# A starting count on four loop semaphores of a fused attention, layer-norm and quantised-FFN kernel

A Trainium2 kernel in raw Bass, reviewed for correctness before it was run.

## The reference

~~~python
import numpy as np
import jax
import jax.numpy as jnp
def _softmax(x, axis=-1):
    return jax.nn.softmax(x, axis=axis)
def _gelu(x):
    return jax.nn.gelu(x, approximate=True)
def _silu(x):
    return jax.nn.silu(x)
def _sigmoid(x):
    return jax.nn.sigmoid(x)
def _layernorm(x, axis=-1, eps=1e-05):
    m = jnp.mean(x, axis=axis, keepdims=True)
    v = jnp.var(x, axis=axis, keepdims=True)
    return (x - m) / jnp.sqrt(v + eps)
def _scatter_add(tgt, idx, src, axis=0):
    return tgt.at[idx].add(src)
def _segment_sum(src, seg, n):
    return jax.ops.segment_sum(src, seg, n)
kernel_name = 'mk_seq_postln_d1_jaxref_r8_5db0ee'
def setup_inputs(seed: int=0):
    np.random.seed(seed)
    _w = jnp.asarray
    def _L0_attn_setup():
        import jax, jax.numpy as jnp
        import numpy as np
        NUM_HEAD = 16
        D_Q = 64
        D_KV = 64
        ROPE_BASE = 10000.0
        def _cos_sin(seq_len, dim):
            pos = jnp.arange(seq_len, dtype=jnp.float32)[:, None]
            ids = jnp.arange(dim // 2, dtype=jnp.float32)
            theta = ROPE_BASE ** (-2.0 * ids) / (dim // 2)
            r = pos * theta[None, :]
            return (jnp.cos(r), jnp.sin(r))
        def _rope(x, cos, sin):
            b, s, d = x.shape
            xv = x.reshape(b, s, d // 2, 2)
            x0, x1 = (xv[..., 0], xv[..., 1])
            out = jnp.stack([x0 * cos - x1 * sin, x1 * cos + x0 * sin], axis=-1)
            return out.reshape(b, s, d)
        key = jax.random.key(seed)
        ks = jax.random.split(key, 10)
        d_model, d_q, d_kv = (128, D_Q, D_KV)
        b, s = (2, 256)
        w = lambda k, i, o: jax.random.normal(k, (i, o), dtype=jnp.float32) * 0.02
        return {'x': jax.random.normal(ks[0], (b, s, d_model), dtype=jnp.float32), 'Wd_q_w': w(ks[1], d_model, d_q), 'Wd_q_b': jnp.zeros((d_q,), jnp.float32), 'Wu_q_w': w(ks[2], d_q, d_model), 'Wu_q_b': jnp.zeros((d_model,), jnp.float32), 'Wq_r_w': w(ks[3], d_q, d_model), 'Wq_r_b': jnp.zeros((d_model,), jnp.float32), 'Wk_r_w': w(ks[4], d_model, d_model), 'Wk_r_b': jnp.zeros((d_model,), jnp.float32), 'Wd_kv_w': w(ks[5], d_model, d_kv), 'Wd_kv_b': jnp.zeros((d_kv,), jnp.float32), 'Wu_k_w': w(ks[6], d_kv, d_model), 'Wu_k_b': jnp.zeros((d_model,), jnp.float32), 'Wu_v_w': w(ks[7], d_kv, d_model), 'Wu_v_b': jnp.zeros((d_model,), jnp.float32), 'Wo_w': w(ks[8], d_model, d_model), 'Wo_b': jnp.zeros((d_model,), jnp.float32)}
    _L0_attn_in = _L0_attn_setup()
    def _L0_ffn_setup():
        import jax, jax.numpy as jnp
        import numpy as np
        BLOCK_SIZE = 32
        FP6_E2M3_MAX = 7.5
        def _build_fp6_e2m3_grid():
            vals = set()
            for bits in range(64):
                s = bits >> 5 & 1
                e = bits >> 3 & 3
                m = bits & 7
                v = m / 8.0 if e == 0 else (1.0 + m / 8.0) * 2.0 ** (e - 1)
                vals.add(-v if s else v)
            return np.array(sorted(vals), dtype=np.float32)
        _GRID = jnp.asarray(_build_fp6_e2m3_grid())
        def _nearest_on_grid(x, grid):
            idx = jnp.clip(jnp.searchsorted(grid, x), 0, grid.shape[0] - 1)
            idx_lo = jnp.maximum(idx - 1, 0)
            v_hi = grid[idx]
            v_lo = grid[idx_lo]
            return jnp.where(jnp.abs(x - v_lo) <= jnp.abs(x - v_hi), v_lo, v_hi)
        def _mx_quantize(t, eps=1e-30):
            rows, K = t.shape
            blocks = t.reshape(rows, K // BLOCK_SIZE, BLOCK_SIZE)
            scales = jnp.maximum(jnp.max(jnp.abs(blocks), axis=-1) / FP6_E2M3_MAX, eps)
            q = _nearest_on_grid(blocks / scales[..., None], _GRID)
            return (q, scales)
        key = jax.random.key(seed)
        k1, k2, k3 = jax.random.split(key, 3)
        x = jax.random.normal(k1, (8, 1024, 128), dtype=jnp.float32)
        weight = jax.random.normal(k2, (128, 128), dtype=jnp.float32) * 0.02
        bias = jax.random.normal(k3, (128,), dtype=jnp.float32) * 0.02
        return {'x': x, 'weight': weight, 'bias': bias}
    _L0_ffn_in = _L0_ffn_setup()
    _d = {'L0_attn_x': _L0_attn_in['x'], 'L0_attn_Wd_q_w': _L0_attn_in['Wd_q_w'], 'L0_attn_Wd_q_b': _L0_attn_in['Wd_q_b'], 'L0_attn_Wu_q_w': _L0_attn_in['Wu_q_w'], 'L0_attn_Wu_q_b': _L0_attn_in['Wu_q_b'], 'L0_attn_Wq_r_w': _L0_attn_in['Wq_r_w'], 'L0_attn_Wq_r_b': _L0_attn_in['Wq_r_b'], 'L0_attn_Wk_r_w': _L0_attn_in['Wk_r_w'], 'L0_attn_Wk_r_b': _L0_attn_in['Wk_r_b'], 'L0_attn_Wd_kv_w': _L0_attn_in['Wd_kv_w'], 'L0_attn_Wd_kv_b': _L0_attn_in['Wd_kv_b'], 'L0_attn_Wu_k_w': _L0_attn_in['Wu_k_w'], 'L0_attn_Wu_k_b': _L0_attn_in['Wu_k_b'], 'L0_attn_Wu_v_w': _L0_attn_in['Wu_v_w'], 'L0_attn_Wu_v_b': _L0_attn_in['Wu_v_b'], 'L0_attn_Wo_w': _L0_attn_in['Wo_w'], 'L0_attn_Wo_b': _L0_attn_in['Wo_b'], 'L0_ffn_weight': _L0_ffn_in['weight'], 'L0_ffn_bias': _L0_ffn_in['bias']}
    _x0 = _d['L0_attn_x']
    _d['L0_attn_x'] = jax.random.normal(jax.random.fold_in(jax.random.key(seed), 1), (1, 2048, 128), dtype=_x0.dtype)
    del _x0
    return _d
def reference(L0_attn_x, L0_attn_Wd_q_w, L0_attn_Wd_q_b, L0_attn_Wu_q_w, L0_attn_Wu_q_b, L0_attn_Wq_r_w, L0_attn_Wq_r_b, L0_attn_Wk_r_w, L0_attn_Wk_r_b, L0_attn_Wd_kv_w, L0_attn_Wd_kv_b, L0_attn_Wu_k_w, L0_attn_Wu_k_b, L0_attn_Wu_v_w, L0_attn_Wu_v_b, L0_attn_Wo_w, L0_attn_Wo_b, L0_ffn_weight, L0_ffn_bias):
    def _L0_attn_ref(x, Wd_q_w, Wd_q_b, Wu_q_w, Wu_q_b, Wq_r_w, Wq_r_b, Wk_r_w, Wk_r_b, Wd_kv_w, Wd_kv_b, Wu_k_w, Wu_k_b, Wu_v_w, Wu_v_b, Wo_w, Wo_b):
        import jax, jax.numpy as jnp
        import numpy as np
        NUM_HEAD = 16
        D_Q = 64
        D_KV = 64
        ROPE_BASE = 10000.0
        def _cos_sin(seq_len, dim):
            pos = jnp.arange(seq_len, dtype=jnp.float32)[:, None]
            ids = jnp.arange(dim // 2, dtype=jnp.float32)
            theta = ROPE_BASE ** (-2.0 * ids) / (dim // 2)
            r = pos * theta[None, :]
            return (jnp.cos(r), jnp.sin(r))
        def _rope(x, cos, sin):
            b, s, d = x.shape
            xv = x.reshape(b, s, d // 2, 2)
            x0, x1 = (xv[..., 0], xv[..., 1])
            out = jnp.stack([x0 * cos - x1 * sin, x1 * cos + x0 * sin], axis=-1)
            return out.reshape(b, s, d)
        b, s, d_model = x.shape
        h = NUM_HEAD
        hd = d_model // h
        scale = jnp.sqrt(jnp.float32(h + D_KV + D_Q))
        def heads(t):
            return t.reshape(b, s, h, hd).transpose(0, 2, 1, 3)
        cos, sin = _cos_sin(s, d_model)
        ct_q = x @ Wd_q_w + Wd_q_b
        qt_c = heads(ct_q @ Wu_q_w + Wu_q_b)
        qt_r = heads(_rope(ct_q @ Wq_r_w + Wq_r_b, cos, sin))
        query = qt_c + qt_r
        ct_kv = x @ Wd_kv_w + Wd_kv_b
        kt_c = heads(ct_kv @ Wu_k_w + Wu_k_b)
        kt_r = heads(_rope(x @ Wk_r_w + Wk_r_b, cos, sin))
        key = kt_c + kt_r
        value = heads(ct_kv @ Wu_v_w + Wu_v_b)
        attn = jnp.einsum('bhqd,bhkd->bhqk', query, key) / scale
        attn = jax.nn.softmax(attn, axis=-1)
        out = jnp.einsum('bhqk,bhkd->bhqd', attn, value)
        out = out.transpose(0, 2, 1, 3).reshape(b, s, d_model)
        return out @ Wo_w + Wo_b
    def _L0_ffn_ref(x, weight, bias):
        import jax, jax.numpy as jnp
        import numpy as np
        BLOCK_SIZE = 32
        FP6_E2M3_MAX = 7.5
        def _build_fp6_e2m3_grid():
            vals = set()
            for bits in range(64):
                s = bits >> 5 & 1
                e = bits >> 3 & 3
                m = bits & 7
                v = m / 8.0 if e == 0 else (1.0 + m / 8.0) * 2.0 ** (e - 1)
                vals.add(-v if s else v)
            return np.array(sorted(vals), dtype=np.float32)
        _GRID = jnp.asarray(_build_fp6_e2m3_grid())
        def _nearest_on_grid(x, grid):
            idx = jnp.clip(jnp.searchsorted(grid, x), 0, grid.shape[0] - 1)
            idx_lo = jnp.maximum(idx - 1, 0)
            v_hi = grid[idx]
            v_lo = grid[idx_lo]
            return jnp.where(jnp.abs(x - v_lo) <= jnp.abs(x - v_hi), v_lo, v_hi)
        def _mx_quantize(t, eps=1e-30):
            rows, K = t.shape
            blocks = t.reshape(rows, K // BLOCK_SIZE, BLOCK_SIZE)
            scales = jnp.maximum(jnp.max(jnp.abs(blocks), axis=-1) / FP6_E2M3_MAX, eps)
            q = _nearest_on_grid(blocks / scales[..., None], _GRID)
            return (q, scales)
        batch_shape = x.shape[:-1]
        in_features = x.shape[-1]
        x2 = x.astype(jnp.float32).reshape(-1, in_features)
        w2 = weight.astype(jnp.float32)
        xq, xs = _mx_quantize(x2)
        wq, ws = _mx_quantize(w2)
        xd = (xq * xs[..., None]).reshape(x2.shape)
        wd = (wq * ws[..., None]).reshape(w2.shape)
        out = xd @ wd.T + bias
        return out.reshape(*batch_shape, -1)
    x = L0_attn_x
    x = _layernorm(x + _L0_attn_ref(x, L0_attn_Wd_q_w, L0_attn_Wd_q_b, L0_attn_Wu_q_w, L0_attn_Wu_q_b, L0_attn_Wq_r_w, L0_attn_Wq_r_b, L0_attn_Wk_r_w, L0_attn_Wk_r_b, L0_attn_Wd_kv_w, L0_attn_Wd_kv_b, L0_attn_Wu_k_w, L0_attn_Wu_k_b, L0_attn_Wu_v_w, L0_attn_Wu_v_b, L0_attn_Wo_w, L0_attn_Wo_b), axis=-1)
    x = _layernorm(x + _L0_ffn_ref(x, L0_ffn_weight, L0_ffn_bias), axis=-1)
    return x
_drawn_inputs = setup_inputs
def setup_inputs(seed=0):
    import zlib
    import numpy as np
    out = dict(_drawn_inputs(seed))
    spreads = {'L0_attn_Wd_q_b': (0.0, 0.8),
     'L0_attn_Wu_q_b': (0.0, 0.8),
     'L0_attn_Wq_r_b': (0.0, 0.8),
     'L0_attn_Wk_r_b': (0.0, 0.8),
     'L0_attn_Wd_kv_b': (0.0, 0.8),
     'L0_attn_Wu_k_b': (0.0, 0.8),
     'L0_attn_Wu_v_b': (0.0, 0.346),
     'L0_attn_Wo_b': (0.0, 0.1)}
    factors = {'L0_attn_Wd_q_w': 8.0,
     'L0_attn_Wu_q_w': 8.0,
     'L0_attn_Wq_r_w': 8.0,
     'L0_attn_Wk_r_w': 8.0,
     'L0_attn_Wd_kv_w': 8.0,
     'L0_attn_Wu_k_w': 8.0,
     'L0_attn_Wu_v_w': 8.0,
     'L0_ffn_bias': 2.949}
    for name, (base, spread) in spreads.items():
        noise = np.random.default_rng([zlib.crc32(name.encode()), seed]).standard_normal(out[name].shape)
        drawn = base * np.exp(spread * noise) if base else spread * noise
        out[name] = jnp.asarray(drawn.astype(out[name].dtype))
    for name, factor in factors.items():
        out[name] = (out[name] * factor).astype(out[name].dtype)
    return out
~~~

## The kernel before

This version passed the check below.

~~~python
from contextlib import ExitStack
import numpy as np
import concourse.bass as bass
from concourse import mybir
ALU = mybir.AluOpType
ACT = mybir.ActivationFunctionType
AX = mybir.AxisListType
F32 = mybir.dt.float32
BF16 = mybir.dt.bfloat16
U32 = mybir.dt.uint32
I32 = mybir.dt.int32
P = 128
S = 2048
D = 128
H = 16
HD = D // H
DL = 64
QC = 512
NC = S // QC
QT = QC // P
KC = S // QC
HQ = 4
NQ = H // HQ
KB = S // P
NPART = 3
KROWS = NPART * NPART * HD
MROWS = NPART
VW = 32
STEPS = NQ * KB
LEAD = 5
FILLS = STEPS * HQ
RING = 3
BLK = 32
NB = D // BLK
FP6_MAX = 7.5
EPS_Q = 1e-30
EPS_LN = 1e-5
INV_TEMP = 1.0 / float(np.sqrt(H + DL + DL))
E0, R0, PVB, MISC = 0, RING, 2 * RING, 2 * RING + 1
FIRST_FILLS = HQ * (KB + LEAD)
MISC_STEP = {"out0": 1, "oT": 4, "wo": 7, "max0": 12, "out1": 17, "max1": 28, "out2": 33, "xT": 36, "ffn": 39,
             "max2": 44, "out3": 49, "max3": 60}
MISC_USE = {name: n for n, name in enumerate(MISC_STEP)}
MISC_FIRST = 2
MISC_N = len(MISC_STEP)
QUANT_STEPS = 13
NEWTON = 12
RSQRT_MAGIC = float(0x5F3759DF)
NORM_GAP = 3
CHAIN_STEPS = NQ + 4 + 4 + 2 + 4 + (QUANT_STEPS - 1) + 4 + 4 + 2
TAIL_USE = {"out0": 0, "oT": 1, "wo": 2, "xT": 3, "ffn": 4}
def misc_before(c, name):
    if isinstance(c, int) and c == NC:
        return MISC_FIRST + MISC_N * NC - 1 + TAIL_USE[name]
    return MISC_FIRST + MISC_N * c + MISC_USE[name]
def prev_fills(n):
    return n - RING + 1 if n >= RING else 0
def tiles(ap):
    return ap.rearrange("p (t d) -> p t d", t=QT)
def spread(col, n):
    return col.unsqueeze(2).to_broadcast([P, n, BLK])
class Chain:
    def __init__(self, eng, semaphore, first=0):
        self.eng, self.sem, self.base, self.k = eng, semaphore, first, 0
    def did(self, ins):
        ins.then_inc(self.sem, 1)
        self.k += 1
    def need(self):
        self.eng.wait_ge(self.sem, self.base + self.k)
def build(nc, xT, x_rows, w_down, w_latent, w_kr, bias_cols, wv_bias, wo, wo_bias, w_ffn, ffn_bias,
          cosT, sinT, ones_rows, ident_in, out):
    nc.disable_value_cache = True
    q_parts = nc.dram_tensor("q_parts", (NPART, P, S), BF16, kind="Internal").ap()
    k_parts = nc.dram_tensor("k_parts", (NPART, P, S), BF16, kind="Internal").ap()
    with ExitStack() as ctx:
        def sb(name, shape, dt):
            return ctx.enter_context(nc.sbuf_tensor(name, shape, dt))
        def sem(name):
            return ctx.enter_context(nc.semaphore(name))
        KS = sb("KS", [P, H, S], BF16)
        QS = sb("QS", [P, NQ, HQ, QC], BF16)
        VS = sb("VS", [P, KB, H, VW], F32)
        probs = sb("probs", [P, 2, HQ, QC], F32)
        xT_sb = sb("xT_sb", [P, S], F32)
        lat = sb("lat", [P, S], F32)
        wd_sb = sb("wd_sb", [P, P], F32)
        wl_sb = sb("wl_sb", [P, 3, P], F32)
        wkr_sb = sb("wkr_sb", [P, 2, P], F32)
        bc_sb = sb("bc_sb", [P, 7], F32)
        bv_sb = sb("bv_sb", [P, P], F32)
        wo_sb = sb("wo_sb", [P, P], F32)
        brow_sb = sb("brow_sb", [1, 2, P], F32)
        wf_sb = sb("wf_sb", [P, P], F32)
        wfT = sb("wfT", [P, P], F32)
        ident = sb("ident", [P, P], F32)
        identb = sb("identb", [P, P], BF16)
        ones_row = sb("ones_row", [1, P], F32)
        work = sb("work", [P, 11, QC], F32)
        kq_bf = sb("kq_bf", [P, 2, NPART, QC], BF16)
        pmax = sb("pmax", [P, 2, HQ * QT, KC], F32)
        negm = sb("negm", [P, HQ * QT], F32)
        negr = sb("negr", [P, HQ * QT], F32)
        mparts = sb("mparts", [P, P], BF16)
        mT = sb("mT", [P, P], BF16)
        rowsum_inv = sb("rowsum_inv", [P, QT, HQ], F32)
        stats = sb("stats", [P, QT, 6], F32)
        mv = sb("mv", [P, QT, 2], F32)
        rstd = sb("rstd", [P, QT], F32)
        var_eps = sb("var_eps", [P, QT], F32)
        neg_half = sb("neg_half", [P, QT], F32)
        nt = sb("nt", [P, QT], F32)
        three_halves = sb("three_halves", [P, QT], F32)
        zeros = sb("zeros", [P, HQ * QT], F32)
        blkmax = sb("blkmax", [P, QT * NB], F32)
        blkscale = sb("blkscale", [P, QT * NB], F32)
        blkinv = sb("blkinv", [P, QT * NB], F32)
        cos_sb = probs[:, 0, :, :].rearrange("p a b -> p (a b)")
        sin_sb = probs[:, 1, :, :].rearrange("p a b -> p (a b)")
        outT, o_rows, oT2, xres, r1, x1, qt_buf, qe_buf, qr_buf, xd, y = [work[:, i, :] for i in range(11)]
        xdT = oT2
        ps = ctx.enter_context(nc.psum_tensor("ps", [P, 8, QC], F32))
        w_loaded = sem("w_loaded")
        late_loaded = sem("late_loaded")
        x_loaded = sem("x_loaded")
        consts_set = sem("consts_set")
        lat_full = sem("lat_full")
        lat_ready = sem("lat_ready")
        proj_full = sem("proj_full")
        proj_used = sem("proj_used")
        rope_step = sem("rope_step")
        qk_ready = sem("qk_ready")
        part1 = sem("part1")
        rest1 = sem("rest1")
        part2 = sem("part2")
        part3 = sem("part3")
        stored = [sem(f"stored{i}") for i in range(2)]
        v_full = sem("v_full")
        v_ready = sem("v_ready")
        wq_ready = sem("wq_ready")
        k_loaded = [sem(f"k_loaded{i}") for i in range(NQ)]
        q_loaded = [sem(f"q_loaded{i}") for i in range(NQ)]
        max_loaded = [sem(f"max_loaded{i}") for i in range(NQ)]
        e_full = sem("e_full")
        e_used = sem("e_used")
        r_full = sem("r_full")
        r_used = sem("r_used")
        pv_done = sem("pv_done")
        out_evac = sem("out_evac")
        neg_ready = sem("neg_ready")
        m_split = sem("m_split")
        misc_full = sem("misc_full")
        misc_used = sem("misc_used")
        dve_step = sem("dve_step")
        guess_ready = sem("guess_ready")
        newton_step = sem("newton_step")
        xd_ready = sem("xd_ready")
        xres_loaded = sem("xres_loaded")
        y_ready = sem("y_ready")
        y_stored = sem("y_stored")
        def bank(i):
            return ps[:, i, :]
        misc_bf = ps[:, MISC, :].bitcast(BF16)[:, 0:P]
        sums = ps[:, MISC, :].rearrange("p (t i w) -> p t i w", t=QT, i=HQ)
        k_src = k_parts.rearrange("i (d h) s -> i d h s", d=HD)
        q_src = q_parts.rearrange("i (d h) s -> (i d) h s", d=HD)
        with nc.Block() as block:
            @block.sync
            def _(sp):
                for dst, src in ((wd_sb[:], w_down), (bc_sb[:], bias_cols), (wkr_sb[:], w_kr), (wl_sb[:], w_latent)):
                    sp.dma_start(dst, src).then_inc(w_loaded, 16)
                for s in range(NC):
                    cols = slice(s * QC, (s + 1) * QC)
                    sp.dma_start(xT_sb[:, cols], xT[:, cols]).then_inc(x_loaded, 16)
                for dst, src in ((wf_sb[:], w_ffn), (cos_sb, cosT), (sin_sb, sinT), (ident[:], ident_in),
                                 (bv_sb[:], wv_bias.partition_broadcast(P)), (wo_sb[:], wo),
                                 (brow_sb[:, 0, :], wo_bias), (brow_sb[:, 1, :], ffn_bias)):
                    sp.dma_start(dst, src).then_inc(late_loaded, 16)
                for quad in range(NQ):
                    sp.dma_start(KS[KROWS:KROWS + MROWS, quad * HQ:(quad + 1) * HQ, :],
                                 ones_rows).then_inc(k_loaded[quad], 16)
                def load_q(chunk, quad):
                    for i in range(NPART):
                        src = q_src[:, quad * HQ:(quad + 1) * HQ, bass.ds(chunk * QC, QC)]
                        sp.dma_start(QS[i * NPART * HD:(i + 1) * NPART * HD, quad, :, :],
                                     src).then_inc(q_loaded[quad], 16)
                def load_k(quad):
                    for i in range(NPART):
                        for j in range(NPART):
                            t = i * NPART + j
                            sp.dma_start(KS[t * HD:(t + 1) * HD, quad * HQ:(quad + 1) * HQ, :],
                                         k_src[i, :, quad * HQ:(quad + 1) * HQ, :]).then_inc(k_loaded[quad], 16)
                for n in range(2 * NC):
                    s = n % NC
                    dst = (k_parts if n < NC else q_parts)[:, :, s * QC:(s + 1) * QC].rearrange("i p s -> p i s")
                    sp.wait_ge(part3, n + 1)
                    sp.dma_start(dst, kq_bf[:, n % 2, :, :]).then_inc(stored[n % 2], 16)
                    if n == NC - 1:
                        for b in range(2):
                            sp.wait_ge(stored[b], 16 * NC // 2)
                        load_k(0)
                    if n == NC:
                        sp.wait_ge(stored[0], 16 * (NC // 2 + 1))
                        load_q(0, 0)
                        load_k(1)
                        load_q(0, 1)
                for quad in range(2, NQ):
                    load_k(quad)
                    load_q(0, quad)
                sp.dma_start(tiles(xres), x_rows[0:QC, :].rearrange("(t p) d -> p t d", p=P)).then_inc(xres_loaded, 16)
                def store_max(quad, misc_uses):
                    sp.wait_ge(misc_used, misc_uses)
                    for i in range(NPART):
                        rows = mT[i * HQ * QT:(i + 1) * HQ * QT, :]
                        dst = QS[KROWS + i:KROWS + i + 1, quad, :, :].rearrange("p h (t q) -> p (h t) q", t=QT)
                        sp.dma_start(dst, rows).then_inc(max_loaded[quad], 16)
                store_max(0, MISC_FIRST)
                for b in range(2):
                    sp.wait_ge(stored[b], 16 * NC)
                def store_y(c):
                    sp.wait_ge(y_ready, QT * (c + 1))
                    dst = out[bass.ds(c * QC, QC), :].rearrange("(t p) d -> p t d", p=P)
                    sp.dma_start(dst, tiles(y)).then_inc(y_stored, 16)
                def chunk_steps(c, last):
                    for quad in range(NQ):
                        if not (last and quad == NQ - 1):
                            store_max((quad + 1) % NQ, misc_before(c, f"max{quad}") + 1)
                        if quad == 0:
                            src = x_rows[bass.ds(c * QC, QC), :].rearrange("(t p) d -> p t d", p=P)
                            sp.dma_start(tiles(xres), src).then_inc(xres_loaded, 16)
                        if not last:
                            sp.wait_ge(e_full, FILLS * c + KB * HQ * (quad + 1))
                            load_q(c + 1, quad)
                        if quad == 2:
                            store_y(c)
                with sp.Fori(0, NC - 1) as c:
                    chunk_steps(c, False)
                chunk_steps(NC - 1, True)
                store_y(NC)
                sp.wait_ge(y_stored, 16 * (NC + 1))
            @block.tensor
            def _(pe):
                pe.wait_ge(w_loaded, 16 * 4)
                pe.wait_ge(x_loaded, 16 * NC)
                for s in range(NC):
                    if s >= 2:
                        pe.wait_ge(lat_ready, s - 1)
                    pe.matmul(bank(PVB + s % 2), wd_sb[:], xT_sb[:, s * QC:(s + 1) * QC],
                              start=True, stop=True).then_inc(lat_full, 1)
                def project(n):
                    s = n % NC
                    cols = slice(s * QC, (s + 1) * QC)
                    b = RING * (n % 2)
                    if n >= 2:
                        pe.wait_ge(proj_used, n - 1)
                    pe.wait_ge(lat_ready, s + 1)
                    if n < NC:
                        pe.matmul(bank(b), wkr_sb[:, 0, :], xT_sb[:, cols], start=True, stop=True)
                        pe.matmul(bank(b + 1), wkr_sb[:, 1, :], xT_sb[:, cols], start=True, stop=True)
                        mm = pe.matmul(bank(b + 2), wl_sb[DL:P, 0, :], lat[DL:P, cols], start=True, stop=True)
                    else:
                        pe.matmul(bank(b), wl_sb[0:DL, 1, :], lat[0:DL, cols], start=True, stop=True)
                        pe.matmul(bank(b + 1), wl_sb[0:DL, 2, :], lat[0:DL, cols], start=True, stop=True)
                        mm = pe.matmul(bank(b + 2), wl_sb[0:DL, 0, :], lat[0:DL, cols], start=True, stop=True)
                    mm.then_inc(proj_full, 1)
                for n in range(NC + 1):
                    project(n)
                for g in range(KB // QT):
                    pe.wait_ge(lat_ready, NC)
                    if g >= 2:
                        pe.wait_ge(v_ready, g - 1)
                    for t in range(QT):
                        kb = g * QT + t
                        mm = pe.matmul(ps[:, PVB + g % 2, t * P:(t + 1) * P], lat[DL:P, kb * P:(kb + 1) * P],
                                       wl_sb[DL:P, 1, :], start=True, stop=True)
                    mm.then_inc(v_full, 1)
                for n in range(NC + 1, 2 * NC):
                    project(n)
                pe.wait_ge(v_ready, KB // QT)
                pe.wait_ge(wq_ready, 1)
                pe.transpose(ps[:, MISC, 0:P], wf_sb[:], ident[:]).then_inc(misc_full, 1)
                def max_fill(fill, quad, mstep, kc):
                    head, qt = divmod(mstep, QT)
                    pe.matmul(bank(R0 + fill % RING), QS[0:KROWS, quad, head, qt * P:(qt + 1) * P],
                              KS[0:KROWS, quad * HQ + head, kc * QC:(kc + 1) * QC],
                              start=True, stop=True).then_inc(r_full, 1)
                def max_parts(splits):
                    pe.wait_ge(m_split, splits)
                    pe.transpose(misc_bf, mparts[:], identb[:]).then_inc(misc_full, 1)
                pe.wait_ge(proj_used, 2 * NC)
                for m in range(KB + LEAD):
                    quad, mstep = divmod(m, KB)
                    if mstep == 0:
                        pe.wait_ge(k_loaded[quad], 16 * (NPART * NPART + 1))
                        pe.wait_ge(q_loaded[quad], 16 * NPART)
                    for kc in range(KC):
                        fill = m * KC + kc
                        if fill >= RING:
                            pe.wait_ge(r_used, fill - RING + 1)
                        max_fill(fill, quad, mstep, kc)
                    if m == KB + 1:
                        pe.wait_ge(misc_used, 1)
                        max_parts(4)
                for quad in range(2, NQ):
                    pe.wait_ge(k_loaded[quad], 16 * (NPART * NPART + 1))
                def misc_job(c, name, splits=None):
                    pe.wait_ge(misc_used, misc_before(c, name))
                    if name.startswith("max"):
                        max_parts(splits)
                    elif name.startswith("out"):
                        pe.wait_ge(out_evac, NQ * c + int(name[3]))
                        for t in range(QT):
                            mm = pe.transpose(ps[:, MISC, t * P:(t + 1) * P], outT[:, t * P:(t + 1) * P], ident[:])
                        mm.then_inc(misc_full, 1)
                    elif name in ("oT", "xT"):
                        if name == "xT":
                            pe.wait_ge(xd_ready, c + 1)
                        rows = o_rows if name == "oT" else xd
                        for t in range(QT):
                            mm = pe.transpose(ps[:, MISC, t * P:(t + 1) * P], rows[:, t * P:(t + 1) * P], ident[:])
                        mm.then_inc(misc_full, 1)
                    else:
                        lhs, rhs, bias = (oT2, wo_sb, 0) if name == "wo" else (xdT, wfT, 1)
                        for t in range(QT):
                            cols = slice(t * P, (t + 1) * P)
                            pe.matmul(ps[:, MISC, cols], ones_row[:], brow_sb[:, bias, :], start=True, stop=False)
                            mm = pe.matmul(ps[:, MISC, cols], lhs[:, cols], rhs[:], start=False, stop=True)
                        mm.then_inc(misc_full, 1)
                def product_v(c, j):
                    quad, kb = divmod(j, KB)
                    pe.wait_ge(e_used, FILLS * c + HQ * (j + 1))
                    if kb == 0:
                        pe.wait_ge(out_evac, NQ * c + quad)
                    for i in range(HQ):
                        mm = pe.matmul(ps[VW * i:VW * (i + 1), PVB, :], VS[:, kb, quad * HQ + i, :],
                                       probs[:, j % 2, i, :], start=(kb == 0), stop=(kb == KB - 1))
                    mm.then_inc(pv_done, 1)
                def chunk_steps(c, last):
                    for j in range(STEPS):
                        quad, kb = divmod(j, KB)
                        ahead, mstep = divmod(j + KB + LEAD, KB)
                        with_max = not last or ahead < NQ
                        if kb == 0:
                            pe.wait_ge(max_loaded[quad], 16 * NPART * (c + 1))
                        if with_max and mstep == 0:
                            pe.wait_ge(q_loaded[ahead % NQ], 16 * NPART * (c + 1 + ahead // NQ))
                        for i in range(HQ):
                            n = HQ * j + i
                            pe.wait_ge(e_used, FILLS * c + prev_fills(n))
                            pe.matmul(bank(E0 + n % RING), KS[0:KROWS + MROWS, quad * HQ + i, kb * P:(kb + 1) * P],
                                      QS[0:KROWS + MROWS, quad, i, :], start=True, stop=True).then_inc(e_full, 1)
                            if with_max:
                                pe.wait_ge(r_used, FIRST_FILLS + FILLS * c + prev_fills(n))
                                max_fill(n, ahead % NQ, mstep, i)
                        if j >= 1:
                            product_v(c, j - 1)
                        for name, step in MISC_STEP.items():
                            unit = int(name[3]) if name.startswith("max") else 0
                            if step == j and not (last and name.startswith("max") and unit == NQ - 1):
                                misc_job(c, name, 4 * (NQ * c + unit + 2))
                    product_v(c, STEPS - 1)
                pe.wait_ge(consts_set, 8)
                pe.wait_ge(v_ready, KB // QT)
                with pe.Fori(0, NC - 1) as c:
                    chunk_steps(c, False)
                chunk_steps(NC - 1, True)
                for name in TAIL_USE:
                    misc_job(NC, name)
            @block.scalar
            def _(act):
                act.wait_ge(w_loaded, 16 * 4)
                for s in range(NC):
                    act.wait_ge(lat_full, s + 1)
                    act.activation(lat[:, s * QC:(s + 1) * QC], bank(PVB + s % 2), ACT.Identity,
                                   bias=bc_sb[:, 0:1]).then_inc(lat_ready, 1)
                for n in range(2 * NC):
                    b = n % 2
                    act.wait_ge(qk_ready, n + 1)
                    if n >= 2:
                        act.wait_ge(stored[b], 16 * (n // 2))
                    act.copy(kq_bf[:, b, 0, :], work[:, 4 + b, :]).then_inc(part1, 1)
                    act.wait_ge(rest1, n + 1)
                    act.copy(kq_bf[:, b, 1, :], work[:, 6 + b, :]).then_inc(part2, 1)
                act.wait_ge(misc_full, 1)
                act.copy(wfT[:], ps[:, MISC, 0:P]).then_inc(misc_used, 1)
                act.wait_ge(misc_full, 2)
                act.copy(mT[:], misc_bf).then_inc(misc_used, 1)
                def evacuate(c, quad):
                    act.wait_ge(pv_done, STEPS * c + KB * (quad + 1))
                    act.wait_ge(misc_full, misc_before(c, f"out{quad}") + 1)
                    act.copy(outT, bank(PVB)).then_inc(out_evac, 1)
                def misc_out(c, name):
                    act.wait_ge(misc_full, misc_before(c, name) + 1)
                    if name.startswith("max"):
                        quad = int(name[3])
                        act.wait_ge(max_loaded[quad], 16 * NPART * (c + 1))
                        act.copy(mT[:], misc_bf).then_inc(misc_used, 1)
                    else:
                        act.copy(oT2 if name == "oT" else xdT, bank(MISC)).then_inc(misc_used, 1)
                def chunk_steps(c, last):
                    for j in range(STEPS):
                        quad, kb = divmod(j, KB)
                        act.wait_ge(pv_done, STEPS * c + max(j - 1, 0))
                        for i in range(HQ):
                            n = HQ * j + i
                            act.wait_ge(e_full, FILLS * c + n + 1)
                            act.activation(probs[:, j % 2, i, :], bank(E0 + n % RING), ACT.Exp,
                                           scale=INV_TEMP).then_inc(e_used, 1)
                        if kb == 0 and quad > 0:
                            evacuate(c, quad - 1)
                        for name, step in MISC_STEP.items():
                            if step + 1 == j and (name in ("oT", "xT") or name.startswith("max")):
                                if not (last and name == "max3"):
                                    misc_out(c, name)
                    evacuate(c, NQ - 1)
                act.wait_ge(proj_used, 2 * NC)
                act.wait_ge(consts_set, 8)
                with act.Fori(0, NC - 1) as c:
                    chunk_steps(c, False)
                chunk_steps(NC - 1, True)
                misc_out(NC, "oT")
                misc_out(NC, "xT")
            @block.vector
            def _(dve):
                def quantise_step(chain, k, x, t, e, r, d, q, n, done):
                    big = 1.5 * 2.0 ** 20
                    mx, sc, inv = blkmax[:, 0:n], blkscale[:, 0:n], blkinv[:, 0:n]
                    def blocks(ap):
                        return ap.rearrange("p (n b) -> p n b", b=BLK)
                    chain.need()
                    if k == 0:
                        chain.did(dve.tensor_reduce(mx, blocks(x), AX.X, ALU.max, apply_absolute_value=True))
                    elif k == 1:
                        chain.did(dve.tensor_scalar(sc, mx, 1.0 / FP6_MAX, EPS_Q, ALU.mult, ALU.max))
                    elif k == 2:
                        chain.did(dve.reciprocal(inv, sc))
                    elif k == 3:
                        chain.did(dve.tensor_tensor(blocks(t), blocks(x), spread(inv, n), ALU.mult))
                    elif k == 4:
                        chain.did(dve.tensor_scalar(e.bitcast(U32), t.bitcast(U32), 0x7F800000, None,
                                                    ALU.bitwise_and))
                    elif k == 5:
                        chain.did(dve.tensor_scalar(e, e, 1.0, None, ALU.max))
                    elif k == 6:
                        chain.did(dve.scalar_tensor_tensor(r, e, big, t, ALU.mult, ALU.add))
                    elif k == 7:
                        chain.did(dve.scalar_tensor_tensor(r, e, -big, r, ALU.mult, ALU.add))
                    elif k == 8:
                        chain.did(dve.tensor_tensor(d, r, t, ALU.subtract))
                    elif k == 9:
                        chain.did(dve.scalar_tensor_tensor(d, e, 1.0 / 16, d, ALU.mult, ALU.is_le))
                    elif k == 10:
                        chain.did(dve.tensor_tensor(d, d, e, ALU.mult))
                    elif k == 11:
                        chain.did(dve.scalar_tensor_tensor(r, d, -0.125, r, ALU.mult, ALU.add))
                    else:
                        dve.tensor_tensor(blocks(q), blocks(r), spread(sc, n), ALU.mult).then_inc(done, 1)
                dve.wait_ge(late_loaded, 16 * 8)
                wchain = Chain(dve, dve_step)
                for k in range(QUANT_STEPS):
                    quantise_step(wchain, k, wf_sb[:], y[:, 0:P], y[:, P:2 * P], y[:, 2 * P:3 * P],
                                  y[:, 3 * P:4 * P], wf_sb[:], NB, wq_ready)
                chain = Chain(dve, rope_step)
                for n in range(2 * NC):
                    s, b = n % NC, n % 2
                    cols = slice(s * QC, (s + 1) * QC)
                    plain, rope, turned = (4, 5, 6) if n < NC else (1, 2, 3)
                    dve.wait_ge(proj_full, n + 1)
                    if n >= 2:
                        dve.wait_ge(rest1, n - 1)
                    chain.did(dve.scalar_tensor_tensor(work[:, 2 + b, :], bank(RING * b), bc_sb[:, rope:rope + 1],
                                                       cos_sb[:, cols], ALU.add, ALU.mult))
                    chain.did(dve.scalar_tensor_tensor(work[:, 8 + b, :], bank(RING * b + 1),
                                                       bc_sb[:, turned:turned + 1], sin_sb[:, cols],
                                                       ALU.add, ALU.mult))
                    chain.need()
                    dve.scalar_tensor_tensor(work[:, 2 + b, :], bank(RING * b + 2), bc_sb[:, plain:plain + 1],
                                             work[:, 2 + b, :], ALU.add, ALU.add).then_inc(proj_used, 1)
                    dve.wait_ge(proj_used, n + 1)
                    dve.tensor_tensor(work[:, 4 + b, :], work[:, 2 + b, :], work[:, 8 + b, :],
                                      ALU.add).then_inc(qk_ready, 1)
                    if n == NC:
                        for g in range(KB // QT):
                            dve.wait_ge(v_full, g + 1)
                            dve.wait_ge(consts_set, 8)
                            dve.tensor_tensor(
                                VS[:, g * QT:(g + 1) * QT, :, 0:HD],
                                bank(PVB + g % 2).rearrange("p (t h d) -> p t h d", t=QT, h=H),
                                bv_sb[:].rearrange("p (h d) -> p h d", h=H).unsqueeze(1).to_broadcast([P, QT, H, HD]),
                                ALU.add).then_inc(v_ready, 1)
                def max_step(fill, before, parity, mstep, kc):
                    dve.wait_ge(r_full, before + fill + 1)
                    dve.tensor_reduce(pmax[:, parity, mstep, kc:kc + 1], bank(R0 + fill % RING), AX.X,
                                      ALU.max).then_inc(r_used, 1)
                def unit_max(parity, used, splits):
                    dve.wait_ge(r_used, used)
                    if splits is not None:
                        dve.wait_ge(m_split, splits)
                    dve.tensor_reduce(negm[:], pmax[:, parity, :, :], AX.X, ALU.max, negate=True).then_inc(neg_ready, 1)
                for m in range(KB + LEAD):
                    quad, mstep = divmod(m, KB)
                    for kc in range(KC):
                        max_step(m * KC + kc, 0, quad % 2, mstep, kc)
                    if mstep == KB - 1:
                        unit_max(0, HQ * KB, None)
                def attn_rows(c, name):
                    quad = (int(name[3]) - 1) % NQ
                    dve.wait_ge(misc_full, misc_before(c, name) + 1)
                    chain.did(dve.reciprocal(rowsum_inv[:], sums[:, :, :, HD]))
                    chain.need()
                    dst = o_rows.rearrange("p (t n i d) -> p t n i d", t=QT, n=NQ, i=HQ)[:, :, quad, :, :]
                    dve.tensor_tensor(dst, sums[:, :, :, 0:HD],
                                      rowsum_inv[:].unsqueeze(3).to_broadcast([P, QT, HQ, HD]),
                                      ALU.mult).then_inc(misc_used, 1)
                def add_residual(c, name, src, dst):
                    dve.wait_ge(misc_full, misc_before(c, name) + 1)
                    dve.tensor_tensor(dst, bank(MISC), src, ALU.add).then_inc(misc_used, 1)
                def norm_step(c, k, name, src, dst, done=None):
                    if k == 0:
                        dve.wait_ge(misc_used, misc_before(c, name) + 1)
                        for t in range(QT):
                            chain.did(dve.bn_stats(stats[:, t, :], src[:, t * P:(t + 1) * P]))
                    elif k == 1:
                        if isinstance(c, int):
                            chain.need()
                        for t in range(QT):
                            chain.did(dve.bn_aggr(mv[:, t, :], stats[:, t, :]))
                    elif k == 2:
                        chain.need()
                        chain.did(dve.tensor_scalar(var_eps[:], mv[:, :, 1], EPS_LN, None, ALU.add))
                        chain.did(dve.tensor_scalar(neg_half[:], mv[:, :, 1], EPS_LN, -0.5, ALU.add, ALU.mult))
                        chain.need()
                        dve.tensor_scalar(rstd[:].bitcast(I32), var_eps[:].bitcast(I32), -0.5, RSQRT_MAGIC,
                                          ALU.mult, ALU.add).then_inc(guess_ready, 1)
                    else:
                        dve.wait_ge(newton_step, NEWTON * (2 * c + (1 if name == "wo" else 2)))
                        for t in range(QT):
                            cols = slice(t * P, (t + 1) * P)
                            ins = dve.tensor_scalar(dst[:, cols], src[:, cols], mv[:, t, 0:1], rstd[:, t:t + 1],
                                                    ALU.subtract, ALU.mult)
                            if done is None:
                                chain.did(ins)
                            else:
                                ins.then_inc(done, 1)
                def after_attention(c, j):
                    for name, step in MISC_STEP.items():
                        if name.startswith("out") and j == step + 1 and not (c_is_tail(c) and name != "out0"):
                            attn_rows(c, name)
                    wo_at, ffn_at = MISC_STEP["wo"] + 1, MISC_STEP["ffn"] + 1
                    if j == wo_at:
                        dve.wait_ge(xres_loaded, 16 * (c + 1))
                        add_residual(c, "wo", xres, r1)
                    if wo_at < j <= wo_at + 3:
                        norm_step(c, j - wo_at - 1, "wo", r1, x1)
                    if j == wo_at + 3 + NORM_GAP:
                        norm_step(c, 3, "wo", r1, x1)
                    if 0 <= j - (wo_at + 4 + NORM_GAP) < QUANT_STEPS:
                        quantise_step(chain, j - (wo_at + 4 + NORM_GAP), x1, qt_buf, qe_buf, qr_buf, xd, xd, QT * NB, xd_ready)
                    if j == ffn_at:
                        add_residual(c, "ffn", x1, qt_buf)
                    if ffn_at < j <= ffn_at + 3:
                        norm_step(c, j - ffn_at - 1, "ffn", qt_buf, y)
                    if j == ffn_at + 3 + NORM_GAP:
                        dve.wait_ge(y_stored, 16 * c)
                        norm_step(c, 3, "ffn", qt_buf, y, y_ready)
                def c_is_tail(c):
                    return isinstance(c, int) and c == NC
                def chunk_steps(c, last):
                    for j in range(STEPS):
                        ahead, mstep = divmod(j + KB + LEAD, KB)
                        if j in (MISC_STEP["wo"] + 3, MISC_STEP["ffn"] + 3):
                            chain.need()
                        if not last or ahead < NQ:
                            for i in range(HQ):
                                max_step(HQ * j + i, FIRST_FILLS + FILLS * c, ahead % 2, mstep, i)
                            if mstep == KB - 1:
                                unit_max(ahead % 2, FIRST_FILLS + FILLS * c + HQ * (j + 1), 4 * (NQ * c + ahead))
                        after_attention(c, j)
                dve.wait_ge(consts_set, 8)
                wsteps = wchain.k
                with dve.Fori(0, NC - 1) as c:
                    chain = Chain(dve, dve_step, wsteps + CHAIN_STEPS * c)
                    chunk_steps(c, False)
                    assert chain.k == CHAIN_STEPS, chain.k
                chain = Chain(dve, dve_step, wsteps + CHAIN_STEPS * (NC - 1))
                chunk_steps(NC - 1, True)
                chain = Chain(dve, dve_step, wsteps + CHAIN_STEPS * NC)
                for j in range(STEPS):
                    after_attention(NC, j)
            @block.gpsimd
            def _(pool):
                pool.memset(ones_row[:], 1.0).then_inc(consts_set, 1)
                pool.memset(VS[:], 0.0).then_inc(consts_set, 1)
                pool.wait_ge(consts_set, 2)
                pool.memset(VS[:, :, :, HD:HD + 1], 1.0).then_inc(consts_set, 1)
                pool.memset(work[:, 0:2, :], 1.0).then_inc(consts_set, 1)
                pool.memset(zeros[:], 0.0).then_inc(consts_set, 1)
                pool.memset(three_halves[:], 1.5).then_inc(consts_set, 1)
                pool.memset(mparts[:], 0.0).then_inc(consts_set, 1)
                pool.wait_ge(late_loaded, 16 * 8)
                pool.tensor_copy(identb[:], ident[:]).then_inc(consts_set, 1)
                for n in range(2 * NC):
                    b = n % 2
                    pool.wait_ge(part1, n + 1)
                    if n >= 2:
                        pool.wait_ge(part2, n - 1)
                    pool.tensor_tensor(work[:, 6 + b, :], work[:, 4 + b, :], kq_bf[:, b, 0, :],
                                       ALU.subtract).then_inc(rest1, 1)
                    pool.wait_ge(part2, n + 1)
                    pool.wait_ge(rest1, n + 1)
                    pool.tensor_tensor(kq_bf[:, b, 2, :], work[:, 6 + b, :], kq_bf[:, b, 1, :],
                                       ALU.subtract).then_inc(part3, 1)
                def mpart(i):
                    return mparts[:, i * HQ * QT:(i + 1) * HQ * QT]
                pool.wait_ge(consts_set, 8)
                def split_max(unit, misc_uses):
                    pool.wait_ge(neg_ready, unit + 1)
                    pool.wait_ge(misc_full, misc_uses)
                    pool.tensor_tensor(mpart(0), negm[:], zeros[:], ALU.add).then_inc(m_split, 1)
                    pool.wait_ge(m_split, 4 * unit + 1)
                    pool.tensor_tensor(negr[:], negm[:], mpart(0), ALU.subtract).then_inc(m_split, 1)
                    pool.wait_ge(m_split, 4 * unit + 2)
                    pool.tensor_tensor(mpart(1), negr[:], zeros[:], ALU.add).then_inc(m_split, 1)
                    pool.wait_ge(m_split, 4 * unit + 3)
                    pool.tensor_tensor(mpart(2), negr[:], mpart(1), ALU.subtract).then_inc(m_split, 1)
                split_max(0, 0)
                def newton(run):
                    pool.wait_ge(guess_ready, run + 1)
                    for k in range(0, NEWTON, 4):
                        if k:
                            pool.wait_ge(newton_step, NEWTON * run + k)
                        pool.tensor_tensor(nt[:], rstd[:], rstd[:], ALU.mult).then_inc(newton_step, 1)
                        pool.wait_ge(newton_step, NEWTON * run + k + 1)
                        pool.tensor_tensor(nt[:], nt[:], neg_half[:], ALU.mult).then_inc(newton_step, 1)
                        pool.wait_ge(newton_step, NEWTON * run + k + 2)
                        pool.tensor_tensor(nt[:], nt[:], three_halves[:], ALU.add).then_inc(newton_step, 1)
                        pool.wait_ge(newton_step, NEWTON * run + k + 3)
                        pool.tensor_tensor(rstd[:], rstd[:], nt[:], ALU.mult).then_inc(newton_step, 1)
                def chunk_steps(c, last):
                    split_max(NQ * c + 1, misc_before(c, "max0"))
                    newton(2 * c)
                    split_max(NQ * c + 2, misc_before(c, "max1"))
                    split_max(NQ * c + 3, misc_before(c, "max2"))
                    newton(2 * c + 1)
                    if not last:
                        split_max(NQ * c + 4, misc_before(c, "max3"))
                with pool.Fori(0, NC - 1) as c:
                    chunk_steps(c, False)
                chunk_steps(NC - 1, True)
                newton(2 * NC)
                newton(2 * NC + 1)
def kernel(**inputs):
    import concourse.bacc as bacc
    from concourse.bass_utils import run_bass_kernel_spmd
    a = {name.replace("L0_attn_", ""): np.asarray(v) for name, v in inputs.items()}
    order = np.arange(D).reshape(H, HD).T.reshape(-1)
    turned = order ^ 1
    x = a["x"].reshape(S, D)
    w_latent = np.concatenate([
        np.stack([a["Wu_q_w"][:, order], a["Wq_r_w"][:, order], a["Wq_r_w"][:, turned]], 1),
        np.stack([a["Wu_k_w"][:, order], a["Wu_v_w"], a["Wu_v_w"]], 1)], 0)
    bias_cols = np.stack([np.concatenate([a["Wd_q_b"], a["Wd_kv_b"]]), a["Wu_q_b"][order], a["Wq_r_b"][order],
                          a["Wq_r_b"][turned], a["Wu_k_b"][order], a["Wk_r_b"][order], a["Wk_r_b"][turned]], 1)
    ids = np.arange(D // 2, dtype=np.float32)
    theta = (np.float32(10000.0) ** (np.float32(-2.0) * ids) / np.float32(D // 2)).astype(np.float32)
    angle = np.arange(S, dtype=np.float32)[None, :] * theta[order // 2][:, None]
    sign = np.where(order % 2 == 0, -1.0, 1.0).astype(np.float32)[:, None]
    arrays = {
        "xT": x.T, "x_rows": x,
        "w_down": np.concatenate([a["Wd_q_w"], a["Wd_kv_w"]], 1),
        "w_latent": w_latent,
        "w_kr": np.stack([a["Wk_r_w"][:, order], a["Wk_r_w"][:, turned]], 1),
        "bias_cols": bias_cols, "wv_bias": a["Wu_v_b"], "wo": a["Wo_w"], "wo_bias": a["Wo_b"].reshape(1, D),
        "w_ffn": a["L0_ffn_weight"], "ffn_bias": a["L0_ffn_bias"].reshape(1, D),
        "cosT": np.cos(angle), "sinT": np.sin(angle) * sign,
        "ones_rows": np.ones((MROWS, HQ, S), mybir.dt.np(BF16)),
        "ident_in": np.eye(P, dtype=np.float32),
    }
    arrays = {k: np.ascontiguousarray(v) for k, v in arrays.items()}
    nc = bacc.Bacc("TRN2", target_bir_lowering=False, num_devices=1)
    args = [nc.dram_tensor(k, v.shape, mybir.dt.from_np(v.dtype), kind="ExternalInput").ap()
            for k, v in arrays.items()]
    out = nc.dram_tensor("out", (S + QC, D), F32, kind="ExternalOutput").ap()
    build(nc, *args, out)
    res = run_bass_kernel_spmd(nc, [arrays], core_ids=[0])
    return res.results[0]["out"][QC:].reshape(1, S, D)
~~~

## The change

In the first trip of the chunk loop, the waits on `e_used`, `pv_done`, `out_evac` and `y_stored` began at a count of zero, so they named no increment. The change gives each of these semaphores one initial credit of `START = 1`. Four small GpSimd memsets of a new tile, `start_sb`, supply the credits. Every wait on the four semaphores is raised by the same amount, so each wait in the loop now rests on a real signal and the steady-state schedule stays as it was.

~~~diff
--- before.py
+++ after.py
@@ -42,8 +42,9 @@
              "max2": 44, "out3": 49, "max3": 60}
 MISC_USE = {name: n for n, name in enumerate(MISC_STEP)}
 MISC_FIRST = 2
 MISC_N = len(MISC_STEP)
+START = 1
 QUANT_STEPS = 13
 NEWTON = 12
 RSQRT_MAGIC = float(0x5F3759DF)
 NORM_GAP = 3
@@ -110,8 +111,9 @@
         neg_half = sb("neg_half", [P, QT], F32)
         nt = sb("nt", [P, QT], F32)
         three_halves = sb("three_halves", [P, QT], F32)
         zeros = sb("zeros", [P, HQ * QT], F32)
+        start_sb = sb("start_sb", [P, 4], F32)
         blkmax = sb("blkmax", [P, QT * NB], F32)
         blkscale = sb("blkscale", [P, QT * NB], F32)
         blkinv = sb("blkinv", [P, QT * NB], F32)
         cos_sb = probs[:, 0, :, :].rearrange("p a b -> p (a b)")
@@ -235,9 +237,9 @@
                 with sp.Fori(0, NC - 1) as c:
                     chunk_steps(c, False)
                 chunk_steps(NC - 1, True)
                 store_y(NC)
-                sp.wait_ge(y_stored, 16 * (NC + 1))
+                sp.wait_ge(y_stored, START + 16 * (NC + 1))
             @block.tensor
             def _(pe):
                 pe.wait_ge(w_loaded, 16 * 4)
                 pe.wait_ge(x_loaded, 16 * NC)
@@ -306,9 +308,9 @@
                     pe.wait_ge(misc_used, misc_before(c, name))
                     if name.startswith("max"):
                         max_parts(splits)
                     elif name.startswith("out"):
-                        pe.wait_ge(out_evac, NQ * c + int(name[3]))
+                        pe.wait_ge(out_evac, START + NQ * c + int(name[3]))
                         for t in range(QT):
                             mm = pe.transpose(ps[:, MISC, t * P:(t + 1) * P], outT[:, t * P:(t + 1) * P], ident[:])
                         mm.then_inc(misc_full, 1)
                     elif name in ("oT", "xT"):
@@ -326,11 +328,11 @@
                             mm = pe.matmul(ps[:, MISC, cols], lhs[:, cols], rhs[:], start=False, stop=True)
                         mm.then_inc(misc_full, 1)
                 def product_v(c, j):
                     quad, kb = divmod(j, KB)
-                    pe.wait_ge(e_used, FILLS * c + HQ * (j + 1))
+                    pe.wait_ge(e_used, START + FILLS * c + HQ * (j + 1))
                     if kb == 0:
-                        pe.wait_ge(out_evac, NQ * c + quad)
+                        pe.wait_ge(out_evac, START + NQ * c + quad)
                     for i in range(HQ):
                         mm = pe.matmul(ps[VW * i:VW * (i + 1), PVB, :], VS[:, kb, quad * HQ + i, :],
                                        probs[:, j % 2, i, :], start=(kb == 0), stop=(kb == KB - 1))
                     mm.then_inc(pv_done, 1)
@@ -344,9 +346,9 @@
                         if with_max and mstep == 0:
                             pe.wait_ge(q_loaded[ahead % NQ], 16 * NPART * (c + 1 + ahead // NQ))
                         for i in range(HQ):
                             n = HQ * j + i
-                            pe.wait_ge(e_used, FILLS * c + prev_fills(n))
+                            pe.wait_ge(e_used, START + FILLS * c + prev_fills(n))
                             pe.matmul(bank(E0 + n % RING), KS[0:KROWS + MROWS, quad * HQ + i, kb * P:(kb + 1) * P],
                                       QS[0:KROWS + MROWS, quad, i, :], start=True, stop=True).then_inc(e_full, 1)
                             if with_max:
                                 pe.wait_ge(r_used, FIRST_FILLS + FILLS * c + prev_fills(n))
@@ -384,9 +386,9 @@
                 act.copy(wfT[:], ps[:, MISC, 0:P]).then_inc(misc_used, 1)
                 act.wait_ge(misc_full, 2)
                 act.copy(mT[:], misc_bf).then_inc(misc_used, 1)
                 def evacuate(c, quad):
-                    act.wait_ge(pv_done, STEPS * c + KB * (quad + 1))
+                    act.wait_ge(pv_done, START + STEPS * c + KB * (quad + 1))
                     act.wait_ge(misc_full, misc_before(c, f"out{quad}") + 1)
                     act.copy(outT, bank(PVB)).then_inc(out_evac, 1)
                 def misc_out(c, name):
                     act.wait_ge(misc_full, misc_before(c, name) + 1)
@@ -398,9 +400,9 @@
                         act.copy(oT2 if name == "oT" else xdT, bank(MISC)).then_inc(misc_used, 1)
                 def chunk_steps(c, last):
                     for j in range(STEPS):
                         quad, kb = divmod(j, KB)
-                        act.wait_ge(pv_done, STEPS * c + max(j - 1, 0))
+                        act.wait_ge(pv_done, START + STEPS * c + max(j - 1, 0))
                         for i in range(HQ):
                             n = HQ * j + i
                             act.wait_ge(e_full, FILLS * c + n + 1)
                             act.activation(probs[:, j % 2, i, :], bank(E0 + n % RING), ACT.Exp,
@@ -559,9 +561,9 @@
                         add_residual(c, "ffn", x1, qt_buf)
                     if ffn_at < j <= ffn_at + 3:
                         norm_step(c, j - ffn_at - 1, "ffn", qt_buf, y)
                     if j == ffn_at + 3 + NORM_GAP:
-                        dve.wait_ge(y_stored, 16 * c)
+                        dve.wait_ge(y_stored, START + 16 * c)
                         norm_step(c, 3, "ffn", qt_buf, y, y_ready)
                 def c_is_tail(c):
                     return isinstance(c, int) and c == NC
                 def chunk_steps(c, last):
@@ -592,8 +594,10 @@
                 pool.memset(VS[:], 0.0).then_inc(consts_set, 1)
                 pool.wait_ge(consts_set, 2)
                 pool.memset(VS[:, :, :, HD:HD + 1], 1.0).then_inc(consts_set, 1)
                 pool.memset(work[:, 0:2, :], 1.0).then_inc(consts_set, 1)
+                for i, first in enumerate((e_used, pv_done, out_evac, y_stored)):
+                    pool.memset(start_sb[:, i:i + 1], 0.0).then_inc(first, START)
                 pool.memset(zeros[:], 0.0).then_inc(consts_set, 1)
                 pool.memset(three_halves[:], 1.5).then_inc(consts_set, 1)
                 pool.memset(mparts[:], 0.0).then_inc(consts_set, 1)
                 pool.wait_ge(late_loaded, 16 * 8)
~~~

## The check

The check is the build for the chip, then a run in the instruction-level simulator with its race detector on. The run must end, and the outputs must be finite and agree with the reference within bounds. The ways it can end:

A. it passes
B. a data race: two accesses to the same memory (SBUF, PSUM or DRAM) that nothing orders, a PSUM bank conflict among them
C. a semaphore race: a wait that different increments can meet, or an increment or clear that is not ordered with a wait and can change what the wait sees
D. deadlock or hang: instructions wait on each other for ever, whether the build finds the cycle, the simulator stops, or the run times out
E. NaN or inf turns up in an output or on the way
F. wrong values: finite, but they differ from the reference by more than the check allows
G. a read of memory that was never written or still holds another tile's data, or an access out of bounds
H. the build refuses the kernel: no space, an operand or instruction that the hardware rules do not allow, or a check of the builder such as low-precision accumulation
I. the chip stops the program with an error

## The review, before the run

The dataflow is unchanged. The questions are whether every wait moved, whether the credits are ordered against the regular increments, and whether mixing the sources is legal.

**Waits against increments**
- `e_used` has two waits, in `product_v` and in PE's `chunk_steps`, and both carry `START`. ACT adds 256 per chunk, 1024 in all, and Pool adds 1. The last wait, `product_v(3, 63)`, asks for 1 + 768 + 256 = 1025, which is exactly the total.
- `pv_done` has two waits, in `evacuate` and in ACT's `chunk_steps`, both shifted. PE adds 64 per chunk. The last `evacuate` asks for 1 + 192 + 64 = 257, the total.
- `out_evac` has two waits, in the "out" branch of `misc_job` and at `kb == 0` in `product_v`, both shifted. ACT adds 4 per chunk. The tail's `out0` asks for 1 + 16 = 17, the total.
- `y_stored` has two waits, in DVE before the second norm's output and at SP's end. Five stores of 16 plus 1 give 81, and the last wait is `START + 16 * (NC + 1)` = 81. DVE asks for 1, 17, 33, 49 and 65.
- No other engine waits on these four. SP paces Q reloads by `e_full`, which has no credit and is not shifted.

**Could a regular increment stand in for the credit?** This would be the semaphore race, and each chain closes it.
- `e_used`: PE's first score matmul waits for `START`. ACT's first exp waits for `e_full`, which that matmul raises. Only Pool can supply the 1.
- `pv_done`: ACT's first exp waits for `START`. PE's first increment comes after `e_used` reaches 1 + 4, so after that exp.
- `out_evac`: `product_v(0, 0)` waits for `START`. ACT's first evacuation needs `pv_done` at 1 + 16, which follows it.
- `y_stored`: DVE waits for 1 before writing `y`. SP waits for `y_ready` at 4 before it issues the first store, so no part of a DMA's 16 can arrive before the credit is seen.

These chains are direct and do not depend on Pool finishing its memsets in program order.

**Deadlock.** The credits follow `pool.wait_ge(consts_set, 2)`, which Pool's own first two memsets satisfy. They come before `pool.wait_ge(late_loaded, 16 * 8)`. Up to the credits, Pool depends on none of the engines now waiting for it. The `consts_set` total is still 8, because the new memsets raise other semaphores.

**Buffers**
- `start_sb` is private. Its four columns are written once each and never read.
- It adds 16 bytes per partition to roughly 182 KiB, below the usable 208 KiB.
- `probs` reuse still waits for the product two steps back: `max(j - 1, 0)` plus the credit is the same event.
- Score-bank reuse with `prev_fills` also waits for the same exp as before.
- `outT` and bank `PVB` keep the order of evacuation, transpose and next product.
- `y` is rewritten only after `c` complete stores, and no two stores are in flight together.

**Expressions.** `START + FILLS * c + ...` has the form already used in `FIRST_FILLS + FILLS * c + ...`, so register lowering is exercised. The last chunk and the tail use plain integers.

**Numerics and layout.** No operand, dtype, shape or PSUM flag changes.

**Least trusted place.** `y_stored` now takes a compute increment of 1 and DMA increments of 16. The Trainium skill's page "DMA: Bandwidth & Descriptors" advises a dedicated semaphore for DMA, zero at first DMA use, with waits at multiples of 16. Here it holds 1, and the waits are 1 + 16c. The arithmetic is still exact. Each wait needs the credit and all 16 increments of every earlier store, and at most one store is outstanding, so partial counts cannot complete it early. Only a tool check that refuses mixed sources would object, and nothing in the code shows one. `misc_used` already takes increments from two engines, ACT and DVE, but that is not a DMA precedent.

Chances: A 86%, B 2%, C 5%, D 2%, E 0.5%, F 1%, G 0.5%, H 2.5%, I 0.5%.

Forecast: A

## The result

The version passed the check.

## Which parts matter

Each of these was run through the same check:

- the change without its part at lines 310 to 332 (from `pe.wait_ge(out_evac, NQ * c + int(name[3]))`) of the kernel before: failed with a data race ("RaceCondition: Single-core race (core 0) / READ(probs) without proper synchronization with prior op WRITE(probs) which is Activation instruction #287, but this READ is only synchronized with Activation instructions through #286. / Prior Instruction I-7747 : ACT Activation wait:S[e_full]>=R[Activation_tmp_7744] out=[dt.float32@probs_set+3584:[[4096, 128], [1, 512]]] in=[dt.float32@ps_set:[[4096, 128], [1, 512]], 0, 0.08333333333333333, 0] func=ActivationFunctionType.Exp  update:S[e_used]++1")
- the change without its part at lines 563 to 596 (from `dve.wait_ge(y_stored, 16 * c)`) of the kernel before: deadlocked ("DeadlockException: Deadlock detected! / simulate(): machine quiescent with 8 timeline(s) still parked — deadlock: /   core 0 I-11601: parked on DeviceAcquire { device: Engine { engine: PE, component: WAIT_STAGE }, role: OTHER, parts: DeviceParts { mask: 65535, mode: 0 } }")

## Why

The run passed, and the two runs with a part left out decide one line and one part of the change.

**The credit has to exist.** In the loop, PE's first score matmul follows `pe.wait_ge(e_used, START + FILLS * c + prev_fills(n))`, which asks for 1 at c = 0, n = 0. ACT's first exp follows `act.wait_ge(pv_done, START + STEPS * c + max(j - 1, 0))`, which also asks for 1.

- In PE's code the `e_used` wait stands before any `product_v`, and `product_v` is the only regular increment of `pv_done`.
- In ACT's code the `pv_done` wait stands before the exps, which are the only regular increments of `e_used`.

Without the Pool memsets PE waits for ACT and ACT waits for PE. The second run left them out and deadlocked, with a PE instruction parked at `WAIT_STAGE`. In the full version Pool raises all four semaphores before `pool.wait_ge(late_loaded, 16 * 8)`, after a wait that only its own memsets feed.

**No regular increment can stand in for the credit.** The score matmul waits for 1, and the first exp waits for `e_full`, which that matmul raises. So only Pool can bring `e_used` to 1. The first product waits for `e_used` 1 + 4 and `out_evac` 1. The first evacuation waits for `pv_done` 1 + 16. DVE waits for `y_stored` 1 before it writes the `y` that the first store sends. After that the credit is a fixed offset.

**A wait left unshifted can be met one event early.** The first run left out the shift on the waits in the "out" job and in `product_v`. With the credit kept, `e_used >= FILLS * c + HQ * (j + 1)` is met one exp early. The reported write is at `probs_set+3584`, and 3584 = 2048 + 3·512, which is `probs[:, 1, 3, :]`, the fourth exp of an odd step.

The count fixes the trip. ACT runs 4 + 16 + 2 = 22 instructions before the loop. By the last exp of chunk 0 it has run 256 exps, three evacuations and six `misc_out` copies more. The sum is 22 + 256 + 3 + 6 = 287, counting from 1 and leaving waits out, and that is the instruction named. The reader is then `product_v(c, STEPS - 1)` at c = 0. It asks for 256 and gets 255 exps plus the credit, which orders it only after #286.

**Why the other steps did not race first.** For j below 63, `product_v(c, j)` is issued after the scores of step j + 1. The last of those waits for `START + FILLS * c + HQ * (j + 1) + 1`, which is stronger than the product's own wait. After step 63 the product comes before any further score, so its own line is the only order. The same score waits cover the loop's `out_evac` waits: at j = 17 PE has waited for exp 68, which ACT runs after `evacuate(c, 0)`. In the tail no score follows, so `out0` depends on 1 + 16 = 17.

**Other slips, not run.** An unshifted `evacuate` would be met after 15 products of a quad, and ACT could copy `PVB` with the sixteenth outstanding. An unshifted `y_stored` wait in DVE would ask for 16 at c = 1, which the credit and 15 of a store's 16 increments could meet. SP's final wait has the same risk at 80.

**Not settled.** The first run removed several shifts and stopped at the `e_used` one, so the `out_evac` lines are not tested separately. The second removed DVE's `START` together with the memsets, and the deadlock follows from the missing memsets alone. The shifts in ACT, in PE's score wait and at SP's end were not left out in any run.

## On a chip

The simulator accepted `y_stored` with a compute increment of 1 under DMA increments of 16, while the Trainium skill's page "DMA: Bandwidth & Descriptors" asks for a dedicated DMA semaphore that is 0 at first DMA use and is waited on at multiples of 16. Whether a chip accepts the mix, with waits at 1 + 16c, is not run.

## The review in hindsight

The forecast was right. Two steps decided it: listing every wait on the four semaphores against its total, and the section "Could a regular increment stand in for the credit?", which shows that the first wait on each can be met only by Pool. The runs agree with both. Without the credit the kernel deadlocks, and without the shift in `product_v` the last exp of a chunk is unordered.

The review also placed its doubt sensibly, on `y_stored`, and settled the counting by noting that at most one store is outstanding. The rule for DMA semaphores on a chip stays open.

It treated all the shifted waits alike, which was enough for the forecast. It did not ask which of them carry the ordering alone. Comparing `HQ * (j + 1)` in `product_v` with the score wait of the next step, `HQ * (j + 1) + 1` for i = 3, would have shown that the product's wait binds only at step 63. That is the place where the run with the part left out failed.

## What to carry to other kernels

When a semaphore is given an initial credit, list every wait on it and raise each by the same amount. A missed wait can be met early, and a missing credit can stop the loop at its first wait. Then look for the step where no other wait ahead of it on the same engine gives the same order, such as the last product of a chunk: a slip can stay hidden in every other step and show only there. Also show that the first wait on the semaphore cannot be met by a regular increment. Do not copy the credit on `y_stored`: a semaphore that DMAs raise should be 0 at first DMA use, as stated under On a chip.
